# A change to a kernel

A Trainium2 kernel in raw Bass. Each change is traced through the code before it is run; then its result is given, and at the end why.

## The inputs

The reference program's inputs, by name, type and shape:

~~~text
L0_attn_x: float32 [2, 1024, 512]
L0_attn_wq: float32 [512, 512]
L0_attn_wk: float32 [512, 512]
L0_attn_wv: float32 [512, 512]
L0_attn_wo: float32 [512, 512]
L0_ffn_W_base: float32 [512, 512]
L0_ffn_b_base: float32 [512]
L0_ffn_W_router: float32 [8, 512]
L0_ffn_A_stack: float32 [8, 16, 512]
L0_ffn_B_stack: float32 [8, 512, 16]
~~~

## The kernel

This version passes the check below. Parts that the changes do not touch are left out, as marked.

~~~python
from contextlib import ExitStack
import numpy as np
import concourse.bass as bass
from concourse import mybir
F32 = mybir.dt.float32
BF16 = mybir.dt.bfloat16
U32 = mybir.dt.uint32
ACT = mybir.ActivationFunctionType
ALU = mybir.AluOpType
AX = mybir.AxisListType
P = 128
B, S, D = 2, 1024, 512
H, HD = 32, 16
E, R = 8, 16
ER = E * R
KT = D // P
CHUNK = 512
CHUNKS = S // CHUNK
TPC = CHUNK // P
NCH = B * CHUNKS
QH = 4
NG = H // QH
ROUNDS = B * NG
GW = QH * HD
TT = S // P
PARTS = 3
SLOTS = 6
KROWS = SLOTS * HD
MROWS = KROWS + 2
THETA = 10000.0
EPS = 1e-5
SCALE = float(HD) ** -0.5
LORA_SCALE = 32.0 / R
MASKED = -1e30
LOWEST = -3e38
RING = 3
G3 = 4
TRIPS3 = B * TT // G3
STAGED = 16 * (5 + KT)
def max_tasks():
    tasks = []
    for i in range(TT):
        width = (i + 1) * P
        for part, w in enumerate([min(width, CHUNK)] + ([width - CHUNK] if width > CHUNK else [])):
            per = min(QH, CHUNK // w)
            per = 1 if per == 3 else per
            for h in range(0, QH, per):
                tasks.append((i, part, h, per, w))
    return tasks
def preln_block(nc, x, wq, wk, wv, wo, w_base, b_base, w_router, a_stack, b_stack, cos_t, sin_t, consts, out):
    tasks = max_tasks()
    NT = len(tasks)
    units = [(1, j) for j in range(TT)] + [(0, j) for j in range(TPC)]
    NU = len(units)
    assert NU % RING == 0 and NT % 2 == 0 and ROUNDS % RING == 1
    last_of = {1: TT - 1, 0: TPC - 1}
    work = [512 - max(0, j - 4 * c) * P for c, j in units]
    share, given = [], 0
    for u in range(NU):
        upto = NT if u >= NU - 2 else min(NT, round(NT * sum(work[:u + 1]) / sum(work[:NU - 2])))
        share.append((given, upto))
        given = upto
    NORM_AT = TT + 1
    with ExitStack() as ctx:
        def sb(name, shape, dt=F32):
            return ctx.enter_context(nc.sbuf_tensor(name, shape, dt))
        def sem(name):
            return ctx.enter_context(nc.semaphore(name))
        v_all = sb("v_all", [P, TT, ROUNDS * GW])
        att = sb("att", [P, TT, ROUNDS * GW])
        cst = sb("cst", [P, 3 * P + E])
        ident_b = sb("ident_b", [P, P], BF16)
        mask_q = sb("mask_q", [P, P], BF16)
        mask_k = sb("mask_k", [P, P], BF16)
# ... lines 75 to 80 left out
        mxp = sb("mxp", [P, QH, TT, 2])
        nm = sb("nm", [P, QH * TT])
        mrow = sb("mrow", [P, 2, P], BF16)
        rc = sb("rc", [P, TPC, QH])
        ident = cst[:, 0:P]
        iota = cst[:, 3 * P:3 * P + E]
        KB = 256
        arena = sb("arena", [P, 94 * KB])
        def region(at, n):
            return arena[:, int(at * KB):int((at + n) * KB)]
        wqkv = region(0, 24).rearrange("p (w k n) -> p w k n", w=3, k=KT)
# ... lines 92 to 94 left out
        qf, t1, sw, t2, ro, r1 = (region(64 + 4 * k, 4).rearrange("p (s n) -> p s n", s=2) for k in range(6))
        pc = region(88, 6).bitcast(BF16).rearrange("p (s a n) -> p s a n", s=2, a=PARTS)
        qs = region(0, 24).bitcast(BF16).rearrange("p (s h n) -> p s h n", s=RING, h=QH)
        ks = region(24, 24).bitcast(BF16).rearrange("p (s h n) -> p s h n", s=RING, h=QH)
        pr = region(48, 24).rearrange("p (s h n) -> p s h n", s=RING, h=QH)
        vs = region(72, 12).rearrange("p (s j h d) -> p s j h d", s=RING, j=TT, h=QH)
        ot = region(84, 4).rearrange("p (c n) -> p c n", c=2)
# ... lines 102 to 111 left out
        ps = ctx.enter_context(nc.psum_tensor("ps", [P, 8, 512], F32))
        pieces = nc.dram_tensor("pieces", [2, PARTS, ROUNDS, QH, HD, S], BF16).ap()
# ... lines 114 to 133 left out
        consts_ready, half_ready = sem("consts_ready"), sem("half_ready")
# ... lines 135 to 137 left out
        m1_ready, rc_ready = sem("m1_ready"), sem("rc_ready")
# ... lines 139 to 142 left out
        t1_ready, ro_ready, p1_ready, r1_ready, p2_ready, p3_ready = (
            sem(n) for n in ("t1_ready", "ro_ready", "p1_ready", "r1_ready", "p2_ready", "p3_ready"))
        stored = [sem(f"stored{s}") for s in range(2)]
        wt_ready, wt_copied = sem("wt_ready"), sem("wt_copied")
        ones_set, vs_ready = sem("ones_set"), sem("vs_ready")
        stack_loaded = [sem(f"stack_loaded{s}") for s in range(RING)]
        rows_ready, rows_loaded = sem("rows_ready"), sem("rows_loaded")
        q_scores, q_reduced = sem("q_scores"), sem("q_reduced")
        nm_ready, mt_ready, misc_free = sem("nm_ready"), sem("mt_ready"), sem("misc_free")
        k_scores, exp_done, pv_done = sem("k_scores"), sem("exp_done"), sem("pv_done")
        o_copied, ot_ready = sem("o_copied"), sem("ot_ready")
# ... lines 154 to 159 left out
        TP, QK, VP = (0, 1), (2, 3, 4, 5), (6, 7)
        KS_BANK, QS_BANK, O_BANK, MISC = 0, 4, 6, 7
        BASE, TR, MM = 0, 4, 6
        def alone(eng):
            eng.sem_inc(carried, 1)
# ... lines 165 to 167 left out
        def _(sp):
# ... lines 169 to 184 left out
            for k in range(NCH):
                b, c = k // CHUNKS, k % CHUNKS
                for m in range(2 * KT):
# ... lines 188 to 191 left out
                    sp.dma_start(dst[row:row + P, :, c * CHUNK:(c + 1) * CHUNK], pc[:, t % 2]).then_inc(stored[t % 2], 16)
# ... lines 193 to 195 left out
            for s in range(2):
                sp.wait_ge(stored[s], 16 * (1 + NCH * KT))
            sp.wait_ge(v_copied, 2 + TPC * NCH)
            def load_round(n, s):
                for qk, dst, use in ((0, qs, (0, 0, 0, 1, 1, 2)), (1, ks, (0, 1, 2, 0, 1, 0))):
                    for slot, part in enumerate(use):
                        src = pieces[qk, part].rearrange("n h d t -> d n h t")[:, bass.ds(n, 1)]
                        sp.dma_start(dst[HD * slot:HD * (slot + 1), s], src.rearrange("d n h t -> d (n h) t")).then_inc(
                            stack_loaded[s], 16)
            def load_rows(n, s):
                sp.wait_ge(rows_ready, n + 1)
                for a in range(2):
                    sp.dma_start(qs[KROWS + a:KROWS + a + 1, s].rearrange("p h (i t) -> p (h i) t", t=P), mrow[0:QH * TT, a, :]).then_inc(
                        rows_loaded, 16)
# ... lines 210 to 223 left out
            sp.wait_ge(misc_free, 1 + 3 * ROUNDS)
# ... lines 225 to 233 left out
        def _(pool):
# ... lines 235 to 238 left out
            with pool.Fori(0, B) as b:
                for c in range(CHUNKS):
# ... lines 241 to 244 left out
                    pool.wait_ge(eps_added, k + 1)
                    nc.gpsimd.tensor_tensor(rstd, veps, mhalf, ALU.pow).then_inc(rstd_ready, 1)
                    for m in range(2 * KT + 1):
                        t = k * 2 * KT + m
                        if m < 2 * KT:
                            pool.wait_ge(qf_ready, t + 1)
                            nc.gpsimd.tensor_tensor(t1[:, m % 2], qf[:, m % 2], cs[:, 0, c * CHUNK:(c + 1) * CHUNK],
                                                    ALU.mult).then_inc(t1_ready, 1)
                        if m >= 1:
                            pool.wait_ge(p2_ready, t)
                            v = (m - 1) % 2
                            nc.gpsimd.tensor_tensor(pc[:, v, 2], r1[:, v], pc[:, v, 1], ALU.subtract).then_inc(p3_ready, 1)
            pool.wait_ge(v_copied, 2 + TPC * NCH)
            for s in range(2):
                pool.wait_ge(stored[s], 16 * (1 + NCH * KT))
            nc.gpsimd.memset(ks[KROWS:MROWS], 1.0).then_inc(ones_set, 1)
            pool.wait_ge(ones_set, 1)
            nc.gpsimd.memset(vs[:, :, :, :, HD:2 * HD], 1.0).then_inc(ones_set, 1)
            def gather_v(n, s):
                src = v_all[:, :, bass.ds(n * GW, GW)].rearrange("p j (h d) -> p j h d", h=QH)
                nc.gpsimd.tensor_copy(vs[:, s, :, :, 0:HD], src).then_inc(vs_ready, 1)
# ... lines 266 to 274 left out
            pool.wait_ge(misc_free, 1 + 3 * ROUNDS)
# ... lines 276 to 289 left out
        def _(act):
            act.sem_inc(v_copied, 2)
            with act.Fori(0, B) as b:
                for c in range(CHUNKS):
# ... lines 294 to 298 left out
                    for m in range(2 * KT + 2):
# ... lines 300 to 303 left out
                        if 1 <= m <= 2 * KT:
                            v = (m - 1) % 2
                            act.wait_ge(ro_ready, t)
                            act.wait_ge(stored[v], 16 + 16 * (k * KT + (m - 1) // 2))
                            nc.scalar.copy(pc[:, v, 0], ro[:, v]).then_inc(p1_ready, 1)
                        if m >= 2:
                            act.wait_ge(r1_ready, t - 1)
                            nc.scalar.copy(pc[:, m % 2, 1], r1[:, m % 2]).then_inc(p2_ready, 1)
                    for t in range(TPC):
                        act.wait_ge(v_ready, k * TPC + t + 1)
                        nc.scalar.copy(v_all[:, c * TPC + t, bass.ds(b * D, D)], ps[:, VP[t % 2]]).then_inc(v_copied, 1)
            def exps(n, u, slot):
                c, j = units[u]
                w = CHUNK - max(0, j - c * TPC) * P
                for hp in range(2):
                    act.wait_ge(k_scores, 2 * NU * n + 2 * u + hp + 1)
                    if hp == 0:
                        act.wait_ge(pv_done, NU * n + u + 1)
                    nc.scalar.activation(pr[:, slot, 2 * hp:2 * hp + 2, 0:w], ps[:, KS_BANK + 2 * hp:KS_BANK + 2 * hp + 2, 0:w],
                                         ACT.Exp, scale=SCALE).then_inc(exp_done, 1)
            def copy_output(n, cc, done):
                act.wait_ge(pv_done, RING + NU * n + done)
                act.wait_ge(ot_ready, 2 * n + cc + 1)
                nc.scalar.copy(ot[:, cc], ps[:, O_BANK]).then_inc(o_copied, 1)
            def act_round(n):
                for u in range(NU):
                    exps(n, u, u % RING)
                    if u == TT:
                        copy_output(n, 0, TT)
                copy_output(n, 1, NU)
# ... lines 334 to 339 left out
            act.wait_ge(misc_free, 1 + 3 * ROUNDS)
            act.sem_inc(tr_copied, 2)
            with act.Fori(0, TRIPS3) as i:
                def copy_tr(y, dst, shape=None):
                    act.wait_ge(tr_ready, i * 3 * G3 + y + 1)
                    src = ps[:, TR + y % 2]
                    src = src.rearrange("p (k n) -> p k n", k=KT) if shape is None else src[:, 0:shape]
                    nc.scalar.copy(dst, src).then_inc(tr_copied, 1)
                def router_exp(u):
                    act.wait_ge(gap_ready, i * G3 + u + 1)
                    nc.scalar.activation(ex[:, u:u + 1], gap[:, u:u + 1], ACT.Exp).then_inc(ex_ready, 1)
# ... lines 351 to 360 left out
        def _(dve):
            steps = [0]
            def link(ins, base):
                steps[0] += 1
                ins.then_inc(dve_step, 1)
                dve.wait_ge(dve_step, base + steps[0])
# ... lines 367 to 369 left out
            nc.vector.tensor_copy(mask_k[:], cst[:, 2 * P:3 * P])
            nc.vector.memset(mxp[:], LOWEST).then_inc(consts_ready, 1)
# ... lines 372 to 374 left out
            with dve.Fori(0, B) as b:
                for c in range(CHUNKS):
# ... lines 377 to 389 left out
                    for m in range(2 * KT + 1):
# ... lines 391 to 400 left out
                        if m >= 1:
                            v = (m - 1) % 2
                            dve.wait_ge(p1_ready, t)
                            dve.wait_ge(p3_ready, t)
                            nc.vector.tensor_tensor(r1[:, v], ro[:, v], pc[:, v, 0], ALU.subtract).then_inc(r1_ready, 1)
            assert steps[0] == CHUNKS * per1
            steps[0] = 0
            base2 = NCH * per1
            for g, dst in enumerate([wbT[:, k] for k in range(KT)] + [arT[:, :, 0:ER], arT[:, :, ER:ER + E], bT[:]]):
# ... lines 410 to 413 left out
                if g == KT + 1:
                    src = src[:, 0:KT * E].rearrange("p (k n) -> p k n", k=KT)
                nc.vector.tensor_copy(dst, src).then_inc(wt_copied, 1)
            dve.sem_inc(q_reduced, 2)
            dve.sem_inc(misc_free, 1)
            def maxima(n, first, upto):
                for k in range(first, upto):
                    i, part, h, per, w = tasks[k]
                    dve.wait_ge(q_scores, NT * n + k + 1)
                    src = ps[:, QS_BANK + k % 2, 0:per * w].rearrange("p (h n) -> p h n", h=per)
                    nc.vector.tensor_reduce(mxp[:, h:h + per, i, part], src, AX.X, ALU.max).then_inc(q_reduced, 1)
            def negated_maxima(n, first=False):
                dve.wait_ge(q_reduced, 2 + NT * (n + 1))
                nc.vector.tensor_reduce(nm[:], mxp[:].rearrange("p h i a -> p (h i) a"), AX.X, ALU.max,
                                        negate=True).then_inc(nm_ready, 1)
                dve.wait_ge(mt_ready, n + 1)
                if not first:
                    dve.wait_ge(rows_loaded, 32 * n)
                rows = ps[0:QH * TT, MISC, 0:P]
                nc.vector.tensor_copy(mrow[0:QH * TT, 0], rows).then_inc(m1_ready, 1)
                dve.wait_ge(m1_ready, n + 1)
                nc.vector.tensor_tensor(mrow[0:QH * TT, 1], rows, mrow[0:QH * TT, 0], ALU.subtract).then_inc(rows_ready, 1)
                dve.wait_ge(rows_ready, n + 1)
                dve.sem_inc(misc_free, 1)
            def normalise(n, cc):
                c = units[0][0] if cc == 0 else units[-1][0]
                dve.wait_ge(ot_ready, 2 + 2 * n + cc + 1)
                o = ps[:, MISC].rearrange("p (t h d) -> p t h d", t=TPC, h=QH)
                nc.vector.reciprocal(rc[:], o[:, :, :, HD]).then_inc(rc_ready, 1)
                dve.wait_ge(rc_ready, 2 * n + cc + 1)
                dst = att[:, c * TPC:(c + 1) * TPC, bass.ds(n * GW, GW)].rearrange("p t (h d) -> p t h d", h=QH)
                nc.vector.tensor_tensor(dst, o[:, :, :, 0:HD], rc[:].unsqueeze(3).broadcast_to([P, TPC, QH, HD]),
                                        ALU.mult).then_inc(misc_free, 1)
            def dve_round(n, following=True):
                for u in range(NU):
                    if following:
                        maxima(n + 1, *share[u])
                    if u == NORM_AT:
                        normalise(n, 0)
                if following:
                    negated_maxima(n + 1)
                normalise(n, 1)
            maxima(0, 0, NT)
            negated_maxima(0, True)
            with dve.Fori(0, (ROUNDS - 1) // RING) as i:
                for u in range(RING):
                    dve_round(i * RING + u)
            dve_round(ROUNDS - 1, False)
# ... lines 462 to 467 left out
            def normal(i, u):
                dve.wait_ge(rstd3, i * G3 + u + 1)
                nc.vector.tensor_scalar(xn[:, u], x1[:, u], mv[:, u, 0:1], rstd[:, u:u + 1],
                                        ALU.subtract, ALU.mult).then_inc(xn3, 1)
# ... lines 472 to 515 left out
        def _(pe):
# ... lines 517 to 563 left out
            def fill_maxima(n, s, first, upto):
                for k in range(first, upto):
                    i, part, h0, per, w = tasks[k]
                    pe.wait_ge(q_reduced, NT * n + k + 1)
                    diagonal = part * CHUNK + w == (i + 1) * P
                    for e in range(per):
                        o = ps[:, QS_BANK + k % 2, e * w:(e + 1) * w]
                        last = mm(o, qs[0:KROWS, s, h0 + e, i * P:(i + 1) * P],
                                  ks[0:KROWS, s, h0 + e, part * CHUNK:part * CHUNK + w], start=True, stop=not diagonal)
                        if diagonal:
                            last = mm(o[:, w - P:w], ident_b[:], mask_q[:], start=False, stop=True)
                    last.then_inc(q_scores, 1)
            def transpose_maxima(n, x_misc):
                pe.wait_ge(nm_ready, n + 1)
                pe.wait_ge(misc_free, x_misc + 1)
                tr(ps[0:QH * TT, MISC, 0:P], nm[:], ident).then_inc(mt_ready, 1)
            def transpose_output(n, cc, x_misc):
                pe.wait_ge(o_copied, 2 * n + cc + 2)
                pe.wait_ge(misc_free, x_misc + 1)
                for t in range(TPC):
                    last = tr(ps[:, MISC, t * P:(t + 1) * P], ot[:, cc, t * P:(t + 1) * P], ident)
                last.then_inc(ot_ready, 1)
            def times_v(n, s, u):
                c, j = units[u]
                q0 = max(0, j - c * TPC) * P
                pe.wait_ge(exp_done, 2 + 2 * NU * n + 2 * u + 2)
                if u == 0:
                    pe.wait_ge(vs_ready, n + 1)
                if j == 0:
                    pe.wait_ge(o_copied, 2 * n + (u > 0) + 1)
                for h in range(QH):
                    last = mm(ps[2 * HD * h:2 * HD * (h + 1), O_BANK, q0:CHUNK], vs[:, s, j, h], pr[:, u % RING, h, 0:CHUNK - q0],
                              start=j == 0, stop=j == last_of[c])
                last.then_inc(pv_done, 1)
            def pe_round(n, s, following=True):
                pe.wait_ge(rows_loaded, 32 * n + 32)
                for u, (c, j) in enumerate(units):
                    q0 = max(0, j - c * TPC) * P
                    w = CHUNK - q0
                    for hp in range(2):
                        pe.wait_ge(exp_done, 2 * NU * n + 2 * u + hp + 1)
                        for e in range(2):
                            h = 2 * hp + e
                            o = ps[:, KS_BANK + h, 0:w]
                            diagonal = j >= c * TPC
                            last = mm(o, ks[0:MROWS, s, h, j * P:(j + 1) * P],
                                      qs[0:MROWS, s, h, c * CHUNK + q0:(c + 1) * CHUNK], start=True, stop=not diagonal)
                            if diagonal:
                                last = mm(o[:, 0:P], ident_b[:], mask_k[:], start=False, stop=True)
                        last.then_inc(k_scores, 1)
                    if following:
                        if u == 0:
                            loads = 16 * 2 * SLOTS
                            pe.wait_ge(stack_loaded[(s + 1) % RING],
                                       n // RING * loads + loads * (1 + (s == RING - 1)) if isinstance(n, int)
                                       else (n - s) * (loads // RING) + loads * (1 + (s == RING - 1)))
                        fill_maxima(n + 1, (s + 1) % RING, *share[u])
                    if u >= 1:
                        times_v(n, s, u - 1)
                    if u == NORM_AT:
                        transpose_output(n, 0, 3 * n + 1)
                times_v(n, s, NU - 1)
                if following:
                    transpose_maxima(n + 1, 3 * n + 2)
                transpose_output(n, 1, 3 * n + 2 + following)
            pe.sem_inc(pv_done, RING)
            pe.sem_inc(ot_ready, 2)
            pe.wait_ge(stack_loaded[0], 16 * 2 * SLOTS)
            fill_maxima(0, 0, 0, NT)
            transpose_maxima(0, 0)
# ... lines 634 to 637 left out
            pe.wait_ge(misc_free, 1 + 3 * ROUNDS)
            with pe.Fori(0, TRIPS3) as i:
                def transposed(y, src):
                    pe.wait_ge(tr_copied, i * 3 * G3 + y + 1)
                    for kt, block_in in enumerate(src):
                        last = tr(ps[:, TR + y % 2, kt * P:(kt + 1) * P], block_in, ident)
                    last.then_inc(tr_ready, 1)
                def blocks(a):
                    return [a[:, kt * P:(kt + 1) * P] for kt in range(KT)]
                def project(u):
                    pe.wait_ge(tr_copied, i * 3 * G3 + 2 + u + 1)
                    pe.wait_ge(mm_read, i * 2 * G3 + u + 1)
                    for kt in range(KT):
                        last = mm(ps[:, MM + u % 2], attT[:, u % 2, kt], wo_sb[:, kt], start=kt == 0, stop=kt == KT - 1)
                    last.then_inc(mm_ready, 1)
                def dense(u):
                    pe.wait_ge(tr_copied, i * 3 * G3 + 2 + G3 + u + 1)
                    pe.wait_ge(mm_read, i * 2 * G3 + G3 + u + 1)
                    for kt in range(KT):
                        last = mm(ps[:, MM + u % 2, 0:ER + E], xnT[:, u % 2, kt], arT[:, kt], start=kt == 0, stop=kt == KT - 1)
                    last.then_inc(mm_ready, 1)
                    pe.wait_ge(y_read, i * G3 + u + 1)
                    for kt in range(KT):
                        mm(ps[:, BASE + u], xnT[:, u % 2, kt], wbT[:, kt], start=kt == 0, stop=False)
# ... lines 662 to 681 left out
_INS = ['L0_attn_x', 'L0_attn_wq', 'L0_attn_wk', 'L0_attn_wv', 'L0_attn_wo', 'L0_ffn_W_base', 'L0_ffn_b_base',
# ... lines 683 to 692 left out
    row, col = np.arange(P)[:, None], np.arange(P)[None, :]
# ... lines 694 to 697 left out
def kernel(**inputs):
    import concourse.bacc as bacc
    from concourse.bass_utils import run_bass_kernel_spmd
    nc = bacc.Bacc("TRN2", target_bir_lowering=False, num_devices=1)
    arrays = {f"in_{name}": np.ascontiguousarray(inputs[name]) for name in _INS}
    arrays.update(_shape_constants())
    args = [nc.dram_tensor(n, a.shape, mybir.dt.from_np(a.dtype), kind="ExternalInput").ap() for n, a in arrays.items()]
    args.append(nc.dram_tensor("out", (B, S, D), F32, kind="ExternalOutput").ap())
    preln_block(nc, *args)
    r = run_bass_kernel_spmd(nc, [arrays], core_ids=[0])
    return r.results[0]["out"]
~~~

## The check

Each version is built for the chip and then run in the instruction-level simulator with its race detector on. The run must end, and the outputs must be finite and agree with the reference within bounds. A version can fail by a data race, a semaphore race, a deadlock, NaN or inf, wrong values, a read of memory that it has not written, or a refusal by the build. The simulator fills memory that was never written with NaN and refuses most reads of bytes that still belong to an earlier tile. The race detector takes semaphore waits and drains, with what follows from them, as order. Queue order serves between TensorE's matmuls and transposes, except in the row-tile case below; on another engine it does not order a compute instruction's write after an earlier compute instruction's read, whatever the distance. It also counts as data races, when nothing orders them, two engines on one PSUM bank and 32-partition quadrant, reads included; two matmuls from different row tiles of one tiling mode into one bank and quadrant; and two Pool instructions in which different Q7 cores both read or both write the same 16 partitions, the cores being counted from each operand's start partition. A wait on an engine's compute instruction covers its earlier compute instructions. Most reads of SBUF or PSUM bytes last written under another tensor's name are refused, padding included.

## Change 1, to the kernel above

~~~diff
--- before.py
+++ after.py
@@ -32,14 +32,14 @@
 SCALE = float(HD) ** -0.5
 LORA_SCALE = 32.0 / R
 MASKED = -1e30
-LOWEST = -3e38
 RING = 3
 G3 = 4
+PC = 4
 TRIPS3 = B * TT // G3
 STAGED = 16 * (5 + KT)
 def max_tasks():
     tasks = []
-    for i in range(TT):
+    for i in [*range(TPC, TT), *range(TPC)]:
         width = (i + 1) * P
         for part, w in enumerate([min(width, CHUNK)] + ([width - CHUNK] if width > CHUNK else [])):
             per = min(QH, CHUNK // w)
@@ -54,13 +54,29 @@
     NU = len(units)
     assert NU % RING == 0 and NT % 2 == 0 and ROUNDS % RING == 1
     last_of = {1: TT - 1, 0: TPC - 1}
-    work = [512 - max(0, j - 4 * c) * P for c, j in units]
-    share, given = [], 0
-    for u in range(NU):
-        upto = NT if u >= NU - 2 else min(NT, round(NT * sum(work[:u + 1]) / sum(work[:NU - 2])))
-        share.append((given, upto))
+    width = [CHUNK - max(0, j - c * TPC) * P for c, j in units]
+    pieces_of_work = [(u, k) for u in range(1, NU) for k in range(3)]
+    spans = [width[u] if k < 2 else width[u - 1] for u, k in pieces_of_work]
+    LATE = sum(t[0] >= TPC for t in tasks)
+    extras, turn_of, given = {}, {}, 0
+    for k, piece in enumerate(pieces_of_work):
+        upto = NT * sum(spans[:k + 1]) // sum(spans)
+        here = []
+        for f in range(given, upto):
+            here.append(f)
+            if f == LATE + 2:
+                here.append("M1")
+        if piece == (TT + 1, 2):
+            here.append("O0")
         given = upto
-    NORM_AT = TT + 1
+        extras[piece] = here
+    extras["end"] = ["M0", "O1"]
+    order = [e for here in extras.values() for e in here]
+    turn_of = {e: k for k, e in enumerate(order)}
+    TURNS = len(order)
+    FIRST_TURNS = NT + 2
+    BANKS = 3
+    assert given == NT and TURNS % BANKS == 0
     with ExitStack() as ctx:
         def sb(name, shape, dt=F32):
             return ctx.enter_context(nc.sbuf_tensor(name, shape, dt))
@@ -78,14 +94,14 @@
         bT = sb("bT", [P, D])
         bias = sb("bias", [P, D])
         small = sb("small", [P, 280])
-        mxp = sb("mxp", [P, QH, TT, 2])
-        nm = sb("nm", [P, QH * TT])
-        mrow = sb("mrow", [P, 2, P], BF16)
-        rc = sb("rc", [P, TPC, QH])
+        mxp = sb("mxp", [P, QH, TPC, 2])
+        nm = sb("nm", [P, CHUNKS, QH, TPC])
+        mrow = sb("mrow", [P, CHUNKS, 2, P], BF16)
+        rc = sb("rc", [P, 2, TPC, QH])
         ident = cst[:, 0:P]
         iota = cst[:, 3 * P:3 * P + E]
         KB = 256
-        arena = sb("arena", [P, 94 * KB])
+        arena = sb("arena", [P, 100 * KB])
         def region(at, n):
             return arena[:, int(at * KB):int((at + n) * KB)]
         wqkv = region(0, 24).rearrange("p (w k n) -> p w k n", w=3, k=KT)
@@ -93,8 +109,8 @@
         xT = region(40, 16).rearrange("p (c k n) -> p c k n", c=2, k=KT)
         cs = region(56, 8).rearrange("p (w n) -> p w n", w=2)
         qf, t1, sw, t2, ro, r1 = (region(64 + 4 * k, 4).rearrange("p (s n) -> p s n", s=2) for k in range(6))
-        pc = region(88, 6).bitcast(BF16).rearrange("p (s a n) -> p s a n", s=2, a=PARTS)
-        qs = region(0, 24).bitcast(BF16).rearrange("p (s h n) -> p s h n", s=RING, h=QH)
+        pc = region(88, 12).bitcast(BF16).rearrange("p (s a n) -> p s a n", s=PC, a=PARTS)
+        qs = region(0, 24).bitcast(BF16).rearrange("p (s c h n) -> p s c h n", s=RING, c=CHUNKS, h=QH)
         ks = region(24, 24).bitcast(BF16).rearrange("p (s h n) -> p s h n", s=RING, h=QH)
         pr = region(48, 24).rearrange("p (s h n) -> p s h n", s=RING, h=QH)
         vs = region(72, 12).rearrange("p (s j h d) -> p s j h d", s=RING, j=TT, h=QH)
@@ -142,15 +158,15 @@
         v_ready, v_copied = sem("v_ready"), sem("v_copied")
         t1_ready, ro_ready, p1_ready, r1_ready, p2_ready, p3_ready = (
             sem(n) for n in ("t1_ready", "ro_ready", "p1_ready", "r1_ready", "p2_ready", "p3_ready"))
-        stored = [sem(f"stored{s}") for s in range(2)]
+        stored = [sem(f"stored{s}") for s in range(PC)]
         wt_ready, wt_copied = sem("wt_ready"), sem("wt_copied")
         ones_set, vs_ready = sem("ones_set"), sem("vs_ready")
         stack_loaded = [sem(f"stack_loaded{s}") for s in range(RING)]
-        rows_ready, rows_loaded = sem("rows_ready"), sem("rows_loaded")
-        q_scores, q_reduced = sem("q_scores"), sem("q_reduced")
-        nm_ready, mt_ready, misc_free = sem("nm_ready"), sem("mt_ready"), sem("misc_free")
+        rows_loaded = [sem(f"rows_loaded{c}") for c in range(CHUNKS)]
+        bank_filled, bank_emptied = sem("bank_filled"), sem("bank_emptied")
+        late_reduced, nm_ready = sem("late_reduced"), sem("nm_ready")
         k_scores, exp_done, pv_done = sem("k_scores"), sem("exp_done"), sem("pv_done")
-        o_copied, ot_ready = sem("o_copied"), sem("ot_ready")
+        o_copied = sem("o_copied")
         xr_loaded, at_ready = sem("xr_loaded"), sem("at_ready")
         tr_ready, tr_copied = sem("tr_ready"), sem("tr_copied")
         mm_ready, mm_read = sem("mm_ready"), sem("mm_read")
@@ -158,8 +174,19 @@
         x1b_ready, gap_ready, ex_ready, h_ready = (sem(n) for n in ("x1b_ready", "gap_ready", "ex_ready", "h_ready"))
         y_psum, y_read, y_stored = sem("y_psum"), sem("y_read"), sem("y_stored")
         TP, QK, VP = (0, 1), (2, 3, 4, 5), (6, 7)
-        KS_BANK, QS_BANK, O_BANK, MISC = 0, 4, 6, 7
+        KS_BANK, RING_BANK, O_BANK = 0, 4, 7
         BASE, TR, MM = 0, 4, 6
+        ATT_DONE = BANKS + FIRST_TURNS + (ROUNDS - 1) * TURNS + 2
+        def turn(n, e):
+            if isinstance(n, int) and n == -1:
+                return e if e in range(NT) else NT + ("M1", "M0").index(e)
+            if isinstance(n, int) and n == ROUNDS - 1:
+                return FIRST_TURNS + TURNS * n + ("O0", "O1").index(e)
+            return n * TURNS + (FIRST_TURNS + turn_of[e])
+        def ring_bank(n, e):
+            if isinstance(n, int):
+                return RING_BANK + turn(n, e) % BANKS
+            return RING_BANK + (FIRST_TURNS + turn_of[e]) % BANKS
         def alone(eng):
             eng.sem_inc(carried, 1)
         block = ctx.enter_context(nc.Block())
@@ -189,24 +216,26 @@
                     sp.wait_ge(p3_ready, 2 + t + 1)
                     dst = pieces[m // KT].rearrange("a n h d t -> (n h d) a t")
                     row = b * NG * GW + (m % KT) * P
-                    sp.dma_start(dst[row:row + P, :, c * CHUNK:(c + 1) * CHUNK], pc[:, t % 2]).then_inc(stored[t % 2], 16)
+                    sp.dma_start(dst[row:row + P, :, c * CHUNK:(c + 1) * CHUNK], pc[:, t % PC]).then_inc(stored[t % PC], 16)
                     if m == 0 and k + 1 < NCH and k >= 1:
                         sp.wait_ge(tp_ready, TPC * k)
                         sp.dma_start(xin[:, (k + 1) % 2], xrows[k + 1]).then_inc(x_loaded[(k + 1) % 2], 16)
-            for s in range(2):
-                sp.wait_ge(stored[s], 16 * (1 + NCH * KT))
+            for s in range(PC):
+                sp.wait_ge(stored[s], 16 * (1 + NCH * 2 * KT // PC))
             sp.wait_ge(v_copied, 2 + TPC * NCH)
             def load_round(n, s):
                 for qk, dst, use in ((0, qs, (0, 0, 0, 1, 1, 2)), (1, ks, (0, 1, 2, 0, 1, 0))):
                     for slot, part in enumerate(use):
-                        src = pieces[qk, part].rearrange("n h d t -> d n h t")[:, bass.ds(n, 1)]
-                        sp.dma_start(dst[HD * slot:HD * (slot + 1), s], src.rearrange("d n h t -> d (n h) t")).then_inc(
-                            stack_loaded[s], 16)
+                        src = pieces[qk, part].rearrange("n h d t -> d n h t")[:, bass.ds(n, 1)].rearrange("d n h t -> d (n h) t")
+                        if qk == 0:
+                            src = src.rearrange("d h (c t) -> d c h t", c=CHUNKS)
+                        sp.dma_start(dst[HD * slot:HD * (slot + 1), s], src).then_inc(stack_loaded[s], 16)
             def load_rows(n, s):
-                sp.wait_ge(rows_ready, n + 1)
-                for a in range(2):
-                    sp.dma_start(qs[KROWS + a:KROWS + a + 1, s].rearrange("p h (i t) -> p (h i) t", t=P), mrow[0:QH * TT, a, :]).then_inc(
-                        rows_loaded, 16)
+                for c, e in ((1, "M1"), (0, "M0")):
+                    sp.wait_ge(bank_emptied, BANKS + turn(n - 1, e) + 1)
+                    for a in range(2):
+                        sp.dma_start(qs[KROWS + a:KROWS + a + 1, s, c].rearrange("p h (i t) -> p (h i) t", t=P),
+                                     mrow[0:QH * TPC, c, a, :]).then_inc(rows_loaded[c], 16)
             for n in range(RING):
                 load_round(n, n)
             load_rows(0, 0)
@@ -221,7 +250,7 @@
                 if n + RING < ROUNDS:
                     sp.wait_ge(pv_done, RING + NU * (n + 1))
                     load_round(n + RING, n % RING)
-            sp.wait_ge(misc_free, 1 + 3 * ROUNDS)
+            sp.wait_ge(bank_emptied, ATT_DONE)
             for b in range(B):
                 sp.dma_start(xr[:, :, b], x[b].rearrange("(j p) d -> p j d", p=P)).then_inc(xr_loaded, 16)
             with sp.Fori(0, TRIPS3) as i:
@@ -244,19 +273,19 @@
                     nc.gpsimd.tensor_scalar(veps, mv[:, :, 1], EPS, 1.0, ALU.add, ALU.mult).then_inc(eps_added, 1)
                     pool.wait_ge(eps_added, k + 1)
                     nc.gpsimd.tensor_tensor(rstd, veps, mhalf, ALU.pow).then_inc(rstd_ready, 1)
-                    for m in range(2 * KT + 1):
+                    for m in range(2 * KT + 2):
                         t = k * 2 * KT + m
                         if m < 2 * KT:
                             pool.wait_ge(qf_ready, t + 1)
                             nc.gpsimd.tensor_tensor(t1[:, m % 2], qf[:, m % 2], cs[:, 0, c * CHUNK:(c + 1) * CHUNK],
                                                     ALU.mult).then_inc(t1_ready, 1)
-                        if m >= 1:
-                            pool.wait_ge(p2_ready, t)
-                            v = (m - 1) % 2
-                            nc.gpsimd.tensor_tensor(pc[:, v, 2], r1[:, v], pc[:, v, 1], ALU.subtract).then_inc(p3_ready, 1)
+                        if m >= 2:
+                            pool.wait_ge(p2_ready, t - 1)
+                            v = (m - 2) % PC
+                            nc.gpsimd.tensor_tensor(pc[:, v, 2], r1[:, m % 2], pc[:, v, 1], ALU.subtract).then_inc(p3_ready, 1)
             pool.wait_ge(v_copied, 2 + TPC * NCH)
-            for s in range(2):
-                pool.wait_ge(stored[s], 16 * (1 + NCH * KT))
+            for s in range(PC):
+                pool.wait_ge(stored[s], 16 * (1 + NCH * 2 * KT // PC))
             nc.gpsimd.memset(ks[KROWS:MROWS], 1.0).then_inc(ones_set, 1)
             pool.wait_ge(ones_set, 1)
             nc.gpsimd.memset(vs[:, :, :, :, HD:2 * HD], 1.0).then_inc(ones_set, 1)
@@ -272,7 +301,7 @@
                     gather_v(n + RING, u)
             pool.wait_ge(pv_done, RING + NU * (ROUNDS - RING))
             gather_v(ROUNDS - 1, (ROUNDS - 1) % RING)
-            pool.wait_ge(misc_free, 1 + 3 * ROUNDS)
+            pool.wait_ge(bank_emptied, ATT_DONE)
             with pool.Fori(0, TRIPS3) as i:
                 for u in range(G3):
                     t = i * G3 + u
@@ -302,13 +331,13 @@
                             act.wait_ge(qk_ready, t + 1)
                             nc.scalar.copy(qf[:, m % 2], ps[:, QK[m % 4]]).then_inc(qf_ready, 1)
                         if 1 <= m <= 2 * KT:
-                            v = (m - 1) % 2
+                            v = (m - 1) % PC
                             act.wait_ge(ro_ready, t)
-                            act.wait_ge(stored[v], 16 + 16 * (k * KT + (m - 1) // 2))
-                            nc.scalar.copy(pc[:, v, 0], ro[:, v]).then_inc(p1_ready, 1)
+                            act.wait_ge(stored[v], 16 + 16 * (k * (2 * KT // PC) + (m - 1) // PC))
+                            nc.scalar.copy(pc[:, v, 0], ro[:, (m - 1) % 2]).then_inc(p1_ready, 1)
                         if m >= 2:
                             act.wait_ge(r1_ready, t - 1)
-                            nc.scalar.copy(pc[:, m % 2, 1], r1[:, m % 2]).then_inc(p2_ready, 1)
+                            nc.scalar.copy(pc[:, (m - 2) % PC, 1], r1[:, m % 2]).then_inc(p2_ready, 1)
                     for t in range(TPC):
                         act.wait_ge(v_ready, k * TPC + t + 1)
                         nc.scalar.copy(v_all[:, c * TPC + t, bass.ds(b * D, D)], ps[:, VP[t % 2]]).then_inc(v_copied, 1)
@@ -321,9 +350,12 @@
                         act.wait_ge(pv_done, NU * n + u + 1)
                     nc.scalar.activation(pr[:, slot, 2 * hp:2 * hp + 2, 0:w], ps[:, KS_BANK + 2 * hp:KS_BANK + 2 * hp + 2, 0:w],
                                          ACT.Exp, scale=SCALE).then_inc(exp_done, 1)
+            def ot_free(n, cc):
+                e = ("O0", "O1")[cc]
+                return FIRST_TURNS if isinstance(n, int) and n == 0 else TURNS * (n - 1) + (FIRST_TURNS + turn_of[e] + 1)
             def copy_output(n, cc, done):
                 act.wait_ge(pv_done, RING + NU * n + done)
-                act.wait_ge(ot_ready, 2 * n + cc + 1)
+                act.wait_ge(bank_filled, ot_free(n, cc))
                 nc.scalar.copy(ot[:, cc], ps[:, O_BANK]).then_inc(o_copied, 1)
             def act_round(n):
                 for u in range(NU):
@@ -337,7 +369,7 @@
                 for u in range(RING):
                     act_round(i * RING + u)
             act_round(ROUNDS - 1)
-            act.wait_ge(misc_free, 1 + 3 * ROUNDS)
+            act.wait_ge(bank_emptied, ATT_DONE)
             act.sem_inc(tr_copied, 2)
             with act.Fori(0, TRIPS3) as i:
                 def copy_tr(y, dst, shape=None):
@@ -367,8 +399,7 @@
             dve.wait_ge(consts_loaded, 16)
             nc.vector.tensor_copy(ident_b[:], ident)
             nc.vector.tensor_copy(mask_q[:], cst[:, P:2 * P])
-            nc.vector.tensor_copy(mask_k[:], cst[:, 2 * P:3 * P])
-            nc.vector.memset(mxp[:], LOWEST).then_inc(consts_ready, 1)
+            nc.vector.tensor_copy(mask_k[:], cst[:, 2 * P:3 * P]).then_inc(consts_ready, 1)
             dve.wait_ge(tables_loaded, 32)
             swap = [l ^ 1 for l in range(32)]
             per1 = 2 * (2 * KT)
@@ -402,7 +433,7 @@
                             v = (m - 1) % 2
                             dve.wait_ge(p1_ready, t)
                             dve.wait_ge(p3_ready, t)
-                            nc.vector.tensor_tensor(r1[:, v], ro[:, v], pc[:, v, 0], ALU.subtract).then_inc(r1_ready, 1)
+                            nc.vector.tensor_tensor(r1[:, v], ro[:, v], pc[:, (m - 1) % PC, 0], ALU.subtract).then_inc(r1_ready, 1)
             assert steps[0] == CHUNKS * per1
             steps[0] = 0
             base2 = NCH * per1
@@ -414,51 +445,52 @@
                 if g == KT + 1:
                     src = src[:, 0:KT * E].rearrange("p (k n) -> p k n", k=KT)
                 nc.vector.tensor_copy(dst, src).then_inc(wt_copied, 1)
-            dve.sem_inc(q_reduced, 2)
-            dve.sem_inc(misc_free, 1)
-            def maxima(n, first, upto):
-                for k in range(first, upto):
-                    i, part, h, per, w = tasks[k]
-                    dve.wait_ge(q_scores, NT * n + k + 1)
-                    src = ps[:, QS_BANK + k % 2, 0:per * w].rearrange("p (h n) -> p h n", h=per)
-                    nc.vector.tensor_reduce(mxp[:, h:h + per, i, part], src, AX.X, ALU.max).then_inc(q_reduced, 1)
-            def negated_maxima(n, first=False):
-                dve.wait_ge(q_reduced, 2 + NT * (n + 1))
-                nc.vector.tensor_reduce(nm[:], mxp[:].rearrange("p h i a -> p (h i) a"), AX.X, ALU.max,
-                                        negate=True).then_inc(nm_ready, 1)
-                dve.wait_ge(mt_ready, n + 1)
-                if not first:
-                    dve.wait_ge(rows_loaded, 32 * n)
-                rows = ps[0:QH * TT, MISC, 0:P]
-                nc.vector.tensor_copy(mrow[0:QH * TT, 0], rows).then_inc(m1_ready, 1)
-                dve.wait_ge(m1_ready, n + 1)
-                nc.vector.tensor_tensor(mrow[0:QH * TT, 1], rows, mrow[0:QH * TT, 0], ALU.subtract).then_inc(rows_ready, 1)
-                dve.wait_ge(rows_ready, n + 1)
-                dve.sem_inc(misc_free, 1)
-            def normalise(n, cc):
+            dve.sem_inc(bank_emptied, BANKS)
+            def maximum(n, e, m):
+                i, part, h, per, w = tasks[e]
+                dve.wait_ge(bank_filled, turn(n, e) + 1)
+                src = ps[:, ring_bank(n, e), 0:per * w].rearrange("p (h n) -> p h n", h=per)
+                if i < TPC:
+                    nc.vector.tensor_reduce(nm[:, 0, h:h + per, i], src, AX.X, ALU.max, negate=True).then_inc(bank_emptied, 1)
+                else:
+                    nc.vector.tensor_reduce(mxp[:, h:h + per, i - TPC, part], src, AX.X, ALU.max).then_inc(bank_emptied, 1)
+                    if e == LATE - 1:
+                        dve.wait_ge(bank_emptied, BANKS + turn(n, e) + 1)
+                        nc.vector.tensor_reduce(nm[:, 1], mxp[:], AX.X, ALU.max, negate=True).then_inc(nm_ready, 1)
+            def split_rows(n, e, m):
+                c = ("M0", "M1").index(e)
+                dve.wait_ge(bank_filled, turn(n, e) + 1)
+                if not (isinstance(m, int) and m == 0):
+                    dve.wait_ge(rows_loaded[c], m * 32)
+                rows = ps[0:QH * TPC, ring_bank(n, e), 0:P]
+                nc.vector.tensor_copy(mrow[0:QH * TPC, c, 0], rows).then_inc(m1_ready, 1)
+                dve.wait_ge(m1_ready, 2 * m + 2 - c)
+                nc.vector.tensor_tensor(mrow[0:QH * TPC, c, 1], rows, mrow[0:QH * TPC, c, 0], ALU.subtract).then_inc(
+                    bank_emptied, 1)
+            def normalise(n, e):
+                cc = ("O0", "O1").index(e)
                 c = units[0][0] if cc == 0 else units[-1][0]
-                dve.wait_ge(ot_ready, 2 + 2 * n + cc + 1)
-                o = ps[:, MISC].rearrange("p (t h d) -> p t h d", t=TPC, h=QH)
-                nc.vector.reciprocal(rc[:], o[:, :, :, HD]).then_inc(rc_ready, 1)
+                dve.wait_ge(bank_filled, turn(n, e) + 1)
+                o = ps[:, ring_bank(n, e)].rearrange("p (t h d) -> p t h d", t=TPC, h=QH)
+                nc.vector.reciprocal(rc[:, cc], o[:, :, :, HD]).then_inc(rc_ready, 1)
                 dve.wait_ge(rc_ready, 2 * n + cc + 1)
                 dst = att[:, c * TPC:(c + 1) * TPC, bass.ds(n * GW, GW)].rearrange("p t (h d) -> p t h d", h=QH)
-                nc.vector.tensor_tensor(dst, o[:, :, :, 0:HD], rc[:].unsqueeze(3).broadcast_to([P, TPC, QH, HD]),
-                                        ALU.mult).then_inc(misc_free, 1)
-            def dve_round(n, following=True):
-                for u in range(NU):
-                    if following:
-                        maxima(n + 1, *share[u])
-                    if u == NORM_AT:
-                        normalise(n, 0)
-                if following:
-                    negated_maxima(n + 1)
-                normalise(n, 1)
-            maxima(0, 0, NT)
-            negated_maxima(0, True)
+                nc.vector.tensor_tensor(dst, o[:, :, :, 0:HD], rc[:, cc].unsqueeze(3).broadcast_to([P, TPC, QH, HD]),
+                                        ALU.mult).then_inc(bank_emptied, 1)
+            for e in [*range(NT), "M1", "M0"]:
+                split_rows(-1, e, 0) if e in ("M1", "M0") else maximum(-1, e, 0)
             with dve.Fori(0, (ROUNDS - 1) // RING) as i:
                 for u in range(RING):
-                    dve_round(i * RING + u)
-            dve_round(ROUNDS - 1, False)
+                    n = i * RING + u
+                    for e in order:
+                        if e in ("M1", "M0"):
+                            split_rows(n, e, n + 1)
+                        elif e in ("O0", "O1"):
+                            normalise(n, e)
+                        else:
+                            maximum(n, e, n + 1)
+            for e in ("O0", "O1"):
+                normalise(ROUNDS - 1, e)
             dve.sem_inc(mm_read, 2)
             dve.sem_inc(y_read, G3)
             dve.sem_inc(x1b_ready, 1)
@@ -561,28 +593,32 @@
             pe.wait_ge(v_copied, 2 + NCH * TPC)
             pe.wait_ge(consts_ready, 1)
             pe.wait_ge(ones_set, 2)
-            def fill_maxima(n, s, first, upto):
-                for k in range(first, upto):
-                    i, part, h0, per, w = tasks[k]
-                    pe.wait_ge(q_reduced, NT * n + k + 1)
+            def extra(n, s, e):
+                bank = ring_bank(n, e)
+                pe.wait_ge(bank_emptied, turn(n, e) + 1)
+                if e in ("M1", "M0"):
+                    c = ("M0", "M1").index(e)
+                    if c == 1:
+                        pe.wait_ge(nm_ready, n + 2)
+                    else:
+                        pe.wait_ge(bank_emptied, BANKS + turn(n, NT - 1) + 1)
+                    last = tr(ps[0:QH * TPC, bank, 0:P], nm[:, c].rearrange("p h i -> p (h i)"), ident)
+                elif e in ("O0", "O1"):
+                    cc = ("O0", "O1").index(e)
+                    pe.wait_ge(o_copied, 2 * n + cc + 2)
+                    for t in range(TPC):
+                        last = tr(ps[:, bank, t * P:(t + 1) * P], ot[:, cc, t * P:(t + 1) * P], ident)
+                else:
+                    i, part, h0, per, w = tasks[e]
+                    v = (s + 1) % RING
                     diagonal = part * CHUNK + w == (i + 1) * P
-                    for e in range(per):
-                        o = ps[:, QS_BANK + k % 2, e * w:(e + 1) * w]
-                        last = mm(o, qs[0:KROWS, s, h0 + e, i * P:(i + 1) * P],
-                                  ks[0:KROWS, s, h0 + e, part * CHUNK:part * CHUNK + w], start=True, stop=not diagonal)
+                    for h in range(per):
+                        o = ps[:, bank, h * w:(h + 1) * w]
+                        last = mm(o, qs[0:KROWS, v, i // TPC, h0 + h, i % TPC * P:(i % TPC + 1) * P],
+                                  ks[0:KROWS, v, h0 + h, part * CHUNK:part * CHUNK + w], start=True, stop=not diagonal)
                         if diagonal:
                             last = mm(o[:, w - P:w], ident_b[:], mask_q[:], start=False, stop=True)
-                    last.then_inc(q_scores, 1)
-            def transpose_maxima(n, x_misc):
-                pe.wait_ge(nm_ready, n + 1)
-                pe.wait_ge(misc_free, x_misc + 1)
-                tr(ps[0:QH * TT, MISC, 0:P], nm[:], ident).then_inc(mt_ready, 1)
-            def transpose_output(n, cc, x_misc):
-                pe.wait_ge(o_copied, 2 * n + cc + 2)
-                pe.wait_ge(misc_free, x_misc + 1)
-                for t in range(TPC):
-                    last = tr(ps[:, MISC, t * P:(t + 1) * P], ot[:, cc, t * P:(t + 1) * P], ident)
-                last.then_inc(ot_ready, 1)
+                last.then_inc(bank_filled, 1)
             def times_v(n, s, u):
                 c, j = units[u]
                 q0 = max(0, j - c * TPC) * P
@@ -595,47 +631,53 @@
                     last = mm(ps[2 * HD * h:2 * HD * (h + 1), O_BANK, q0:CHUNK], vs[:, s, j, h], pr[:, u % RING, h, 0:CHUNK - q0],
                               start=j == 0, stop=j == last_of[c])
                 last.then_inc(pv_done, 1)
+            def key_scores(n, s, u, hp):
+                c, j = units[u]
+                q0 = CHUNK - width[u]
+                pe.wait_ge(exp_done, 2 * NU * n + 2 * u + hp + 1)
+                for h in (2 * hp, 2 * hp + 1):
+                    diagonal = j >= c * TPC
+                    o = ps[:, KS_BANK + h]
+                    last = mm(o[:, 0:width[u]], ks[0:MROWS, s, h, j * P:(j + 1) * P], qs[0:MROWS, s, c, h, q0:CHUNK],
+                              start=True, stop=not diagonal)
+                    if diagonal:
+                        last = mm(o[:, 0:P], ident_b[:], mask_k[:], start=False, stop=True)
+                last.then_inc(k_scores, 1)
+            def first_scores(n, s):
+                pe.wait_ge(rows_loaded[1], 32 * n + 32)
+                for hp in range(2):
+                    key_scores(n, s, 0, hp)
             def pe_round(n, s, following=True):
-                pe.wait_ge(rows_loaded, 32 * n + 32)
-                for u, (c, j) in enumerate(units):
-                    q0 = max(0, j - c * TPC) * P
-                    w = CHUNK - q0
-                    for hp in range(2):
-                        pe.wait_ge(exp_done, 2 * NU * n + 2 * u + hp + 1)
-                        for e in range(2):
-                            h = 2 * hp + e
-                            o = ps[:, KS_BANK + h, 0:w]
-                            diagonal = j >= c * TPC
-                            last = mm(o, ks[0:MROWS, s, h, j * P:(j + 1) * P],
-                                      qs[0:MROWS, s, h, c * CHUNK + q0:(c + 1) * CHUNK], start=True, stop=not diagonal)
-                            if diagonal:
-                                last = mm(o[:, 0:P], ident_b[:], mask_k[:], start=False, stop=True)
-                        last.then_inc(k_scores, 1)
-                    if following:
-                        if u == 0:
-                            loads = 16 * 2 * SLOTS
-                            pe.wait_ge(stack_loaded[(s + 1) % RING],
-                                       n // RING * loads + loads * (1 + (s == RING - 1)) if isinstance(n, int)
-                                       else (n - s) * (loads // RING) + loads * (1 + (s == RING - 1)))
-                        fill_maxima(n + 1, (s + 1) % RING, *share[u])
-                    if u >= 1:
-                        times_v(n, s, u - 1)
-                    if u == NORM_AT:
-                        transpose_output(n, 0, 3 * n + 1)
+                if following:
+                    loads = 16 * 2 * SLOTS
+                    pe.wait_ge(stack_loaded[(s + 1) % RING], (n - s) * (loads // RING) + loads * (1 + (s == RING - 1)))
+                for u in range(1, NU):
+                    if u == TT:
+                        pe.wait_ge(rows_loaded[0], 32 * n + 32)
+                    for k in range(3):
+                        if k < 2:
+                            key_scores(n, s, u, k)
+                        else:
+                            times_v(n, s, u - 1)
+                        for e in extras[u, k]:
+                            if following or e == "O0":
+                                extra(n, s, e)
                 times_v(n, s, NU - 1)
                 if following:
-                    transpose_maxima(n + 1, 3 * n + 2)
-                transpose_output(n, 1, 3 * n + 2 + following)
+                    first_scores(n + 1, (s + 1) % RING)
+                for e in extras["end"]:
+                    if following or e == "O1":
+                        extra(n, s, e)
             pe.sem_inc(pv_done, RING)
-            pe.sem_inc(ot_ready, 2)
             pe.wait_ge(stack_loaded[0], 16 * 2 * SLOTS)
-            fill_maxima(0, 0, 0, NT)
-            transpose_maxima(0, 0)
+            for e in [*range(NT), "M1", "M0"]:
+                extra(-1, -1, e)
+            first_scores(0, 0)
             with pe.Fori(0, (ROUNDS - 1) // RING) as i:
                 for u in range(RING):
                     pe_round(i * RING + u, u)
             pe_round(ROUNDS - 1, 0, False)
-            pe.wait_ge(misc_free, 1 + 3 * ROUNDS)
+            pe.wait_ge(bank_emptied, ATT_DONE)
             with pe.Fori(0, TRIPS3) as i:
                 def transposed(y, src):
                     pe.wait_ge(tr_copied, i * 3 * G3 + y + 1)
~~~

### Trace

1. Hunks in order.
- Constants: `LOWEST` goes and `PC = 4` comes. The task order becomes i = 4..7, then 0..3.
- Schedule: `share` is replaced by `extras`, `order`, `turn_of`, `TURNS` and `BANKS`.
- Buffers: `mxp`, `nm`, `mrow` and `rc` are reshaped, `arena` is 100 KB, `pc` has 4 slots, and `qs` gains a chunk dimension.
- Semaphores: `bank_filled`, `bank_emptied`, `late_reduced` and `rows_loaded[2]` are new.
- PSUM: ring banks 4 to 6, O bank 7.
- SP: stores, `load_round`, `load_rows`.
- Pool: the third piece runs one step later.
- ACT: `pc` slots and `ot_free`.
- DVE: `maximum`, `split_rows`, `normalise`.
- PE: `extra`, `key_scores`, `first_scores`, `pe_round`.

2. Task counts. i=4 gives 4+1, i=5 gives 4+2, i=6 gives 4+4, and i=7 gives 4+4, so LATE = 27. i=0..3 give 1+2+4+4 = 11. NT = 38, `TURNS` = 42, and 42 % 3 = 0. The spans sum to 12672. At the end of u=9 the sum is 11264, so 33 tasks are given. M1 sits after f=29 at position 30, tasks 30..32 take 31..33, O0 is 34, tasks 33..37 take 35..39, M0 is 40 and O1 is 41. The asserts hold.

3. Do PE and DVE agree on turns? Prologue: tasks take 0..37, M1 38, M0 39, and both loops use `[*range(NT), "M1", "M0"]`. Round 0 starts at 40. Round 14 ends at 40+588+41 = 669. Round 15 uses 40+630 = 670 and 671. `ATT_DONE` = 3+40+630+2 = 675, which is 3 plus 672 increments. Symbolic rounds drop n·42 from the bank index, which is harmless modulo 3.

4. PSUM ring. PE waits `bank_emptied >= turn+1`, so turn t starts once turn t-3 has been emptied. DVE increments on the last instruction that reads the bank, in each of its three functions. Banks 4, 5 and 6 therefore never have a reader and a writer at once. At phase entry the three credits come from a `dve.sem_inc`, which does not itself prove that the last `wt_copied` tensor_copy finished. The PE lines before the round, with their weight waits and banks, are left out, so nothing is concluded there.

5. Is `mxp` fully written without the memset? It holds only i = 4..7, and each has parts 0 and 1, since the width is at least 640. At e=26 DVE waits `bank_emptied` for its own turn before it reads `mxp`, which covers the earlier reduces. The next round's first `mxp` write follows `bank_filled` past M1, which PE filled after `nm_ready`. Read and overwrite are ordered.

6. `nm`. M1 waits `nm_ready, n + 2` (1 in the prologue, 2 in round 0). M0 waits for `turn(n, NT - 1)` emptied. Overwrites of either half wait on a `bank_filled` later than the transpose that read it. The shapes are [P,4,4] from [P,4,4,2], and the transpose input is [128,16] into 16 PSUM partitions. These are legal.

7. `mrow`. Before round m's rows, DVE waits `rows_loaded[c] >= 32m`, which is all loads issued for that chunk so far. `m1_ready` is 2m+1 for M1 and 2m+2 for M0, the order in which they run. SP waits `bank_emptied` at BANKS + turn + 1, after the subtract. The row order (h i) matches the destination "(h i) t" with strides 512 and 128.

8. Does `first_scores(n+1)` before M0 deadlock? It needs `rows_loaded[1]` for n+1. That needs M1 of n+1, filled at u=9 of round n, and SP issues the c=1 pair before it waits for M0. SP's earlier waits are M0 of round n, filled at the end of round n-1, and at most `pv_done` of round n. `times_v(n, s, NU - 1)` precedes `first_scores`, so either order of SP's left-out loop lines gets through. `rows_loaded[0]` is awaited at u=8, long after M0. No cycle appears.

9. `ot` reuse. `ot_free` in symbolic round 0 gives -42+40+34+1 = 33 for O0 and 40 for O1, both reached in the prologue. In round 1 it gives 75, the fill count after turn 74, which is O0 of round 0. For n=15 it gives 14·42+75 = 663 for O0. PE's `o_copied, 2n+cc+2` is as before. `times_v` of unit 8 at u=9 needs copy 0, which ACT makes after exps(8), whose scores were issued at u=8.

10. `rc[:, cc]` overwrite. The reciprocal follows a fill that itself waited for emptying up to t-3, which covers last round's multiply, except for O1 of round 15 (turn 671 after turn 669), where DVE's own wait on `rc_ready` for O0 covers it. `rc_ready` counts O0, O1 in order.

11. Phase 1 slots. Piece q uses slot q%4 on SP, ACT, Pool and DVE, and 8 per chunk keeps this aligned. ACT waits 16+16(2k+(m-1)//4), the q//4 earlier stores plus a credit. The final wait is 16·9: eight stores per slot plus the credit. The increment that gives each `stored` its first 16 lies in left-out lines, so it is not judged here.

12. Pool now waits only for p2 of piece m-2 at step m. What then keeps `t1[:, m % 2]` from being overwritten while DVE reads piece m-2? The write waits `qf_ready, t + 1`. ACT issued that copy after step m-1's `act.wait_ge(ro_ready, t)`, which means ro of piece m-2 is done if `ro_ready` rides on the add that consumes t1 (left out). At m=0 and 1 the previous chunk's step 2KT supplies the same order. For `r1`, DVE's `p3_ready >= t` with credit 2 means p3 of piece t-3, exactly the slot's last reader. The last trip m=9 waits for k·8+8, which arrives. DVE step m needs p3 from Pool step m-1, so no cycle forms.

13. `qs` layout. 24 KB is 12288 bf16 = 3·2·4·512. Readers use `i // TPC`, `i % TPC * P` and q0 up to 512 within chunk c, which matches the load "d h (c t) -> d c h t". The source is now four-dimensional, [16,2,4,512] with steps 1024, 512, 16384 and 1, where it was three-dimensional. Could the build refuse it? The Trainium skill states no such dimension limit for a DMA, dim 0 alone carries partitions, and the innermost run is contiguous. This stays a risk in the builder, not a finding.

14. `qs` overwrite. `load_round(n+3)` follows `pv_done` for all of round n, which implies its key scores. Tasks reading that slot ran a round earlier.

15. Space. `pc` ends at 100 KB, the arena's end. The arena grows 6 KB. The full total cannot be formed from the printed tensors.

16. Weighing. No certain fault appears. The riskiest new access is PE's early score of round n+1, which reads the chunk 1 max rows; `pe.wait_ge(rows_loaded[1], 32 * n + 32)` closes it. The leftover doubts are the four-dimensional load and the left-out credits for `stored`. The forecast is a pass.

Verdict before the run: it passes the check (chance of passing: 70 in 100).

### Result

The version passed the check.

## Why change 1 passed

A near version failed with a semaphore race:

~~~text
SemaphoreRace: PE (I-3427) waits for semaphore $140 rows_loaded >= 32, which can be met by SP (I-184) (incremented it to 16), SP (I-185) (incremented it to 32) and also by SP (I-187) (incremented it to 48), SP (I-188) (incremented it to 64): on hardware the wait may pass after either.
~~~

From that version to this one (the hunks that bear on the fault; 2 others are left out):

~~~diff
--- before.py
+++ after.py
@@ -163,5 +163,5 @@
         ones_set, vs_ready = sem("ones_set"), sem("vs_ready")
         stack_loaded = [sem(f"stack_loaded{s}") for s in range(RING)]
-        rows_loaded = sem("rows_loaded")
+        rows_loaded = [sem(f"rows_loaded{c}") for c in range(CHUNKS)]
         bank_filled, bank_emptied = sem("bank_filled"), sem("bank_emptied")
         late_reduced, nm_ready = sem("late_reduced"), sem("nm_ready")
@@ -236,5 +236,5 @@
                     for a in range(2):
                         sp.dma_start(qs[KROWS + a:KROWS + a + 1, s, c].rearrange("p h (i t) -> p (h i) t", t=P),
-                                     mrow[0:QH * TPC, c, a, :]).then_inc(rows_loaded, 16)
+                                     mrow[0:QH * TPC, c, a, :]).then_inc(rows_loaded[c], 16)
             for n in range(RING):
                 load_round(n, n)
@@ -462,5 +462,5 @@
                 dve.wait_ge(bank_filled, turn(n, e) + 1)
                 if not (isinstance(m, int) and m == 0):
-                    dve.wait_ge(rows_loaded, m * 64 - 32 * c)
+                    dve.wait_ge(rows_loaded[c], m * 32)
                 rows = ps[0:QH * TPC, ring_bank(n, e), 0:P]
                 nc.vector.tensor_copy(mrow[0:QH * TPC, c, 0], rows).then_inc(m1_ready, 1)
@@ -645,5 +645,5 @@
                 last.then_inc(k_scores, 1)
             def first_scores(n, s):
-                pe.wait_ge(rows_loaded, 64 * n + 32)
+                pe.wait_ge(rows_loaded[1], 32 * n + 32)
                 for hp in range(2):
                     key_scores(n, s, 0, hp)
@@ -654,5 +654,5 @@
                 for u in range(1, NU):
                     if u == TT:
-                        pe.wait_ge(rows_loaded, 64 * n + 64)
+                        pe.wait_ge(rows_loaded[0], 32 * n + 32)
                     for k in range(3):
                         if k < 2:
~~~

The new code awaits the two chunks' max rows separately, so counting their loads was the easiest thing to break. SP issues the "M1" pair, waits only for `bank_emptied`, then issues the "M0" pair. For round 0 nothing makes it wait for the first pair to land. The near version counted both pairs on one `rows_loaded`. Its message says PE's wait for 32 can be met by SP I-184 and I-185 (to 16, 32) and also by I-187 and I-188 (to 48, 64), likely the M1 and M0 pairs of round 0.

The DMA page gives the rule: with two DMAs in flight on one semaphore, the later one's early engine increments can fill the count before the earlier one has landed. PE could then read chunk 1 rows of `qs` too soon.

Here `.then_inc(rows_loaded[c], 16)` and `pe.wait_ge(rows_loaded[1], 32 * n + 32)` ask for every load issued so far on that semaphore. The next pair of chunk 1 needs the next M1, which PE fills only after that wait. The next M0 is likewise filled after the wait at `u == TT`. DVE's `m * 32` is exact too. The old kernel issued both loads of a round together and awaited both with `32 * n + 32`.

On a chip. No chip run of this version is shown, and a pass in the simulator leaves that open.

The trace in hindsight. The forecast was right. Steps 7 and 8 carried it: `rows_loaded[c]` covers all loads issued for that chunk, and the early scores wait on chunk 1 alone. Recounted: 38 tasks, 42 turns, M1 at position 30 in the u=9 work, `ATT_DONE` 675. The gap is that step 8 tested PE's waits for a cycle only, and step 16 says the line closes the access without asking whether M0 loads could meet it. The pass settles that the four-dimensional load of step 13 builds, and that the left-out credits of step 11 and the `ro_ready` assumption of step 12 gave no fault in the simulator. Steps 4 and 8 also leaned on left-out lines.

To carry over. When a change splits one awaited group of DMA loads into two groups awaited separately, check that each increment a wait does not count is ordered after that wait or after the increments it counts; a semaphore for each group, as here, keeps the other group's increments out of the count.
